# A change to a kernel

A Trainium2 kernel in Tile for eight cores. Each change is traced through the code before it is run; then its result is given, and at the end why.

## The inputs

From the reference program:

~~~python
kernel_name = 'mk_macaron_d1_jaxref_r8_a8f6b9'
_drawn_inputs = setup_float32
def setup_float32(seed: int=0):
    np.random.seed(seed)
    _w = jnp.asarray
    def _L0_attn_setup():
        import jax, jax.numpy as jnp
        import numpy as np
        B, L = (2, 512)
        D_MODEL, D_INNER, D_STATE, D_CONV, DT_RANK = (128, 256, 16, 4, 64)
        EPS = 1e-05
        key = jax.random.key(0)
        ks = jax.random.split(key, 8)
        s = lambda k, shape, scale=0.02: jax.random.normal(k, shape, jnp.float32) * scale
        A_init = jnp.tile(jnp.arange(1, D_STATE + 1, dtype=jnp.float32), (D_INNER, 1))
        return {'x': jax.random.normal(ks[0], (B, L, D_MODEL), jnp.float32), 'W_in': s(ks[1], (D_MODEL, 2 * D_INNER)), 'conv_w': s(ks[2], (D_INNER, D_CONV), 0.2), 'conv_b': jnp.zeros((D_INNER,), jnp.float32), 'W_x': s(ks[3], (D_INNER, DT_RANK + 2 * D_STATE)), 'W_dt': s(ks[4], (DT_RANK, D_INNER), 0.1), 'b_dt': jnp.full((D_INNER,), -4.6, jnp.float32), 'A_log': jnp.log(A_init), 'D_skip': jnp.ones((D_INNER,), jnp.float32), 'W_out': s(ks[5], (D_INNER, D_MODEL)), 'ln_g': jnp.ones((D_MODEL,), jnp.float32), 'ln_b': jnp.zeros((D_MODEL,), jnp.float32)}
    _L0_attn_in = _L0_attn_setup()
    def _L0_ffn_setup():
        import jax, jax.numpy as jnp
        import numpy as np
        B, S, DIM, FFN, E = (4, 256, 128, 512, 8)
        key = jax.random.key(0)
        k0, k1, k2, k3 = jax.random.split(key, 4)
        scale = 0.02
        return {'hidden_states': jax.random.normal(k0, (B, S, DIM), jnp.float32), 'router_w': jax.random.normal(k1, (DIM, E), jnp.float32) * scale, 'router_b': jnp.zeros((E,), jnp.float32), 'w1': jax.random.normal(k2, (E, DIM, 2 * FFN), jnp.float32) * scale, 'w2': jax.random.normal(k3, (E, FFN, DIM), jnp.float32) * scale}
    _L0_ffn_in = _L0_ffn_setup()
    _d = {'L0_attn_x': _L0_attn_in['x'], 'L0_attn_W_in': _L0_attn_in['W_in'], 'L0_attn_conv_w': _L0_attn_in['conv_w'], 'L0_attn_conv_b': _L0_attn_in['conv_b'], 'L0_attn_W_x': _L0_attn_in['W_x'], 'L0_attn_W_dt': _L0_attn_in['W_dt'], 'L0_attn_b_dt': _L0_attn_in['b_dt'], 'L0_attn_A_log': _L0_attn_in['A_log'], 'L0_attn_D_skip': _L0_attn_in['D_skip'], 'L0_attn_W_out': _L0_attn_in['W_out'], 'L0_attn_ln_g': _L0_attn_in['ln_g'], 'L0_attn_ln_b': _L0_attn_in['ln_b'], 'L0_ffn_router_w': _L0_ffn_in['router_w'], 'L0_ffn_router_b': _L0_ffn_in['router_b'], 'L0_ffn_w1': _L0_ffn_in['w1'], 'L0_ffn_w2': _L0_ffn_in['w2']}
    _x0 = _d['L0_attn_x']
    _d['L0_attn_x'] = jax.random.normal(jax.random.fold_in(jax.random.key(0), 1), (2, 1024, 128), dtype=_x0.dtype)
    del _x0
    return _d
def setup_float32(seed=0):
    import zlib
    import numpy as np
    out = dict(_drawn_inputs(seed))
    spreads = {'L0_attn_conv_b': (0.0, 0.1),
     'L0_attn_b_dt': (-4.599999904632568, 0.6),
     'L0_attn_D_skip': (1.0, 0.2),
     'L0_attn_ln_g': (1.0, 0.2),
     'L0_attn_ln_b': (0.0, 0.1),
     'L0_ffn_router_b': (0.0, 0.8)}
    factors = {'L0_attn_W_x': 8.0,
     'L0_attn_W_dt': 8.0,
     'L0_attn_A_log': 8.0,
     'L0_ffn_router_w': 8.0,
     'L0_ffn_w1': 8.0,
     'L0_ffn_w2': 8.0}
    for name, (base, spread) in spreads.items():
        noise = np.random.default_rng([zlib.crc32(name.encode()), seed]).standard_normal(out[name].shape)
        drawn = base * np.exp(spread * noise) if base else spread * noise
        out[name] = jnp.asarray(drawn.astype(out[name].dtype))
    for name, factor in factors.items():
        out[name] = (out[name] * factor).astype(out[name].dtype)
    return out
def setup_inputs():
    return {k: jnp.asarray(v).astype(jnp.bfloat16) for k, v in setup_float32(0).items()}
~~~

## The kernel

This version passes the check below. Lines that stand in the diff are not repeated here, as marked.

~~~python
import concourse.bass as bass
from concourse import mybir
from concourse.libnrt import (
    PhysicalAddress,
    get_dma_mask_from_physical,
    logical_to_physical_core_id,
)
from concourse.kernels.custom_comms.operand import DstId, remote_transfer
F32 = mybir.dt.float32
F16 = mybir.dt.float16
BF = mybir.dt.bfloat16
U32 = mybir.dt.uint32
I32 = mybir.dt.int32
ACTF = mybir.ActivationFunctionType
ALU = mybir.AluOpType
POOL = mybir.EngineType.Pool
PEE = mybir.EngineType.PE
P = 128
T = 256
NE = 8
S = 16
SH = 8
BL = 64
NOV = 3
NB = NE + NOV
SLOTS = NB * BL
NG = NE // 2 + NOV
# ... lines 28 to 33 stand in the diff
        "L0_attn_A_log": (("core_b", "hbm"), None),
    }
def phys_of(arm, rank):
    base = arm.logical - arm.logical % 8
    return logical_to_physical_core_id(base + rank, arm.node_id_4, trn_type="TRN2")
def engines(ps, pds, per):
    taken, out = 0, []
    for pd in pds:
        free = get_dma_mask_from_physical(ps, pd) & ~taken
        mine = [e for e in range(ENG) if free >> e & 1][:per]
        assert len(mine) == per
        m = sum(1 << e for e in mine)
        taken |= m
        out.append(m)
    return out
def send(tcc, arm, moves, sem, per):
    ps = arm.pa.phys
    pds = [phys_of(arm, r) for r, _, _ in moves]
    masks = engines(ps, pds, per)
    tr = []
    for (r, src, dst), pd, m in zip(moves, pds, masks):
        pa = PhysicalAddress.from_phys(pd)
        tr.append(
            remote_transfer(
                dst_ids=[DstId(rid=pa.rid, pnc=pa.pnc)],
                dma_engine_mask=m,
                remote_sem=sem.sem,
                src=src,
                dst=dst,
            )
        )
    tcc.remote_dma_fused(tr)
def kernel(tc, ins, outs):
    nc = tc.nc
    with (
# ... lines 69 to 75 stand in the diff
    V, A, G, PE, SP = nc.vector, nc.scalar, nc.gpsimd, nc.tensor, nc.sync
    full = lambda t: t[tuple(slice(None) for _ in t.shape)]
    g = lambda k: full(ins["L0_attn_" + k])
    r = lambda k: full(ins["L0_ffn_" + k])
    out = full(outs[0])
    def st(name, shape, dt=F16):
        return sb.tile(shape, dt, name=name)
    def psum(name):
        return tc.tile_pool(name=name, bufs=1, space=bass.MemoryType.PSUM)
# ... lines 85 to 97 stand in the diff
        SP.dma_start(out=w1[:, e:e + 2, :], in_=r("w1")[e:e + 2].rearrange("e p f -> p e f"))
    for e in range(0, NE, 2):
        SP.dma_start(out=w2[:, e:e + 2], in_=r("w2")[e:e + 2].rearrange("e (p k) d -> p e k d", k=4))
    w_in = st("w_in", [P, 512], BF)
    SP.dma_start(out=w_in[:], in_=g("W_in"))
    cw = st("cw", [P, 256, 4], BF)
    SP.dma_start(out=cw[:], in_=g("conv_w").partition_broadcast(P))
    w_x = st("w_x", [P, 2, 96], BF)
    SP.dma_start(out=w_x[:], in_=g("W_x").rearrange("(h p) c -> p h c", p=P))
    w_dt = st("w_dt", [64, 256], BF)
    SP.dma_start(out=w_dt[:], in_=g("W_dt"))
    a_log = st("a_log", [P, SH], BF)
    for hf in range(2):
        SP.dma_start(out=a_log[hf * 64:(hf + 1) * 64, :], in_=g("A_log")[:, hf * SH:(hf + 1) * SH])
    w_out = st("w_out", [P, 2, P], BF)
    SP.dma_start(out=w_out[:], in_=g("W_out").rearrange("(h p) c -> p h c", p=P))
    vecs = st("vecs", [2, 3, P], BF)
    for i, k in enumerate(("conv_b", "b_dt", "D_skip")):
        SP.dma_start(out=vecs[:, i, :], in_=g(k).rearrange("(h p) -> h p", p=P))
    ln_g = st("ln_g", [P, P], BF)
# ... lines 118 to 131 stand in the diff
    iota8 = st("iota8", [P, NE], U32)
    G.iota(iota8[:], pattern=[[1, NE]], base=0, channel_multiplier=0)
    e64 = st("e64", [P, 2, NE])
    G.iota(e64[:, 0, :], pattern=[[BL, NE]], base=0, channel_multiplier=0, **imprecise)
# ... lines 136 to 144 stand in the diff
    G.iota(iota3[:], pattern=[[1, NOV]], base=0, channel_multiplier=0, **imprecise)
# ... lines 146 to 153 stand in the diff
    halo = st("halo", [2, 2, 2, P])
    dtA = st("dtA", [P, 4, T], F32)
    UA = st("UA", [P, 4, 2, 64])
    BA = st("BA", [P, 4, 2, S])
# ... lines 158 to 208 stand in the diff
        mi = rot.tile([P, 2, 8], U32, name="mi")
        oh = rot.tile([P, 2, NE], F16, name="oh")
        for j in range(2):
            V.max(mx[:, j, :], lg[:, j, :])
        for j in range(2):
# ... lines 214 to 235 stand in the diff
        for tgt, base in ((cs, False), (cq, True)):
            for j in range(2):
                if base:
                    mm(tgt[:, j, :], ones16[:], e64[:, 0, :], True, False)
# ... lines 240 to 245 stand in the diff
        V.tensor_scalar(ov[:], cnt, (1.0 - 1e-3) / BL, RM, ALU.mult, ALU.add)
        V.tensor_tensor_scan(out=inc[:], data0=nrm8[:], data1=ov[:], initial=0.0, op0=ALU.add, op1=ALU.add)
        V.scalar_tensor_tensor(out=dd[:], in0=ov[:], scalar=float(-BL), in1=dconst[:], op0=ALU.mult, op1=ALU.add)
        V.scalar_tensor_tensor(out=dd[:], in0=inc[:], scalar=float(BL), in1=dd[:], op0=ALU.mult, op1=ALU.add)
        gq = rot.tile([P, 2, NE], F32, name="gq")
        V.scalar_tensor_tensor(out=gq[:], in0=cs, scalar=float(BL), in1=dd[:].unsqueeze(1).to_broadcast([P, 2, NE]),
                               op0=ALU.is_ge, op1=ALU.mult)
        V.tensor_tensor(out=gq[:], in0=cq, in1=gq[:], op=ALU.add)
        V.tensor_tensor(out=gq[:], in0=gq[:], in1=oh[:], op=ALU.mult)
# ... lines 255 to 262 stand in the diff
        ef = rot.tile([1, NOV], F32, name="ef")
# ... lines 264 to 290 stand in the diff
            else:
                w = w1[:, bass.ds(ev[b - NE], 1), half * 512:(half + 1) * 512].rearrange("p a f -> p (a f)")
            return w.rearrange("p (m k) -> p k m", k=4)[:, k, :]
        def w2_of(b, k):
            if b < NE:
                return w2[:, b, k, :]
            return w2[:, bass.ds(ev[b - NE], 1), k, :].rearrange("p a d -> p (a d)")
        hh = rot.tile([P, NB, 4, BL], F16, name="hh", bufs=1)
        def up(step):
            qs = [bank(), bank()]
            n = len(step) * 256
            for half in range(2):
                for i, b in enumerate(step):
                    for k in range(4):
                        c = (4 * i + k) * BL
                        yield lambda c=c, b=b, half=half, k=k: mm(
                            qs[half][:, c:c + BL], w1_of(b, half, k), xs[:, b * BL:(b + 1) * BL])
            def evac():
                sa = rot.tile([P, 512], F16, name="sa")
                A.activation(sa[:, 0:n], qs[0][:, 0:n], ACTF.Silu)
# ... lines 311 to 316 stand in the diff
                f()
        def mix(main, side, every):
            n = 0
            for f in main:
                f()
                n += 1
                if n % every == 0:
                    f2 = next(side, None)
                    if f2 is not None:
                        f2()
        def chain(*steps):
            for s_ in steps:
# ... lines 329 to 362 stand in the diff
        def bb():
# ... lines 364 to 384 stand in the diff
        for arm in tc.SwitchCoreId([POOL], n=256):
# ... lines 386 to 398 stand in the diff
                mm(pc[:, h * 512 + sft:h * 512 + T], Wk[:, k, h * P:(h + 1) * P], xT[:, 0:T - sft], k == 3, False)
        hT = st("hT", [P, 4])
        ph = acc()
# ... lines 402 to 413 stand in the diff
            A.activation(xc[:, h, :], pc[:, h * 512:h * 512 + T], ACTF.Silu, bias=cols[:, 0, h:h + 1])
        A.activation(sz[:].rearrange("p a b -> p (a b)"), pz[:, 0:512], ACTF.Silu)
        A.preload_act_table_set(LNEXP)
        pd = acc()
        for h in range(2):
            mm(pd[0:96, 0:T], w_x[:, h, :], xc[:, h, :], h == 0, h == 1)
        dbl = st("dbl", [96, T])
        V.tensor_copy(dbl[:], pd[0:96, 0:T])
        pB = acc()
        for j in range(2):
            for h in range(2):
                mm(pB[:, j * S:(j + 1) * S], xc[:, h, j * P:(j + 1) * P], w_x[:, h, 64:80], h == 0, h == 1)
        BT = st("BT", [P, 2, S])
        V.tensor_copy(BT[:].rearrange("p a b -> p (a b)"), pB[:, 0:2 * S])
        for arm in tc.SwitchCoreId([POOL], n=256):
            rank = arm.logical % 8
            q, die = rank % 4, rank & 4
# ... lines 431 to 437 stand in the diff
        lx = st("lx", [P, 2, T], F32)
# ... lines 439 to 476 stand in the diff
            rank = arm.logical % 8
            q, die = rank % 4, rank & 4
            for hf in range(2):
                send(tcc, arm, [(die + p, dt[(p % 2) * 64:(p % 2) * 64 + 64, p // 2, :],
                                 dtA[hf * 64:hf * 64 + 64, q, :]) for p in range(4)], s_dt, 4)
        make_bd(1, 0)
        for arm in tc.SwitchCoreId([POOL], n=256):
            rank = arm.logical % 8
            q, die = rank % 4, rank & 4
            send(tcc, arm, [(die + p, UT[:, p].rearrange("p j c -> p (j c)"), UA[:, q].rearrange("p j c -> p (j c)"))
# ... lines 487 to 535 stand in the diff
            send(tcc, arm, [(die + p, ys[:, p, :], Y[(q % 2) * 64:(q % 2) * 64 + 64, q // 2, :]) for p in range(4)], s_y, 4)
# ... lines 537 to 551 stand in the diff
                                   op0=ALU.subtract, op1=ALU.mult)
        for j in range(2):
# ... lines 554 to 561 stand in the diff
    xlo = st("xlo", [P, 2, P])
    with tc.collective(replica_groups=[list(range(8))], sems=7,
                       shared_outs=[halo[:], dtA[:], UA[:], BA[:], CA[:], Y[:], fin[:]]) as tcc:
        s_halo, s_dt, s_u, s_b, s_c, s_y, s_fin = tcc.sems
        ffn([x_sb], lambda j: x_sb[:, j, :], lambda j: x_sb[:, j, :], lambda j: x1[:, j, :], "1", BF)
# ... lines 567 to 573 stand in the diff
                send(tcc, arm, [(0, x3[:].rearrange("p a b -> p (a b)"), fin[:, rank].rearrange("p a b -> p (a b)"))], s_fin, 8)
            else:
                tcc.wait_inc(s_fin, 7 * 8, acquire=[fin[:]])
        of = out.rearrange("b (c p j) d -> p (b c) (j d)", c=4, p=P)
        SP.dma_start(out=of[:, 0], in_=x3[:].rearrange("p j d -> p (j d)"))
        SP.dma_start(out=of[:, 1:4], in_=fin[:, 1:4].rearrange("p q j d -> p q (j d)"))
        A.dma_start(out=of[:, 4:8], in_=fin[:, 4:8].rearrange("p q j d -> p q (j d)"))
~~~

## The check

Each version is built for the chip and then run in the instruction-level simulator with its race detector on. The run must end, and the outputs must be finite and agree with the reference within bounds. A version can fail by a data race, a semaphore race, a deadlock, NaN or inf, wrong values, a read of memory that it has not written, or a refusal by the build. The simulator fills memory that was never written with NaN and refuses most reads of bytes that still belong to an earlier tile. Tile gives a tile its slot at its first write; tiles of one tag take their slots in the order in which the code first writes them, while other ready work may be reordered; a deadlock over slots is found when the kernel is built.

## Change 1, to the kernel above

~~~diff
--- before.py
+++ after.py
@@ -28,6 +28,7 @@
 ENG = 16
 RM = 12582912.0
 ACTE = mybir.EngineType.Activation
+DVEE = mybir.EngineType.DVE
 def input_shard_spec():
     return {
         "L0_attn_x": ("core_a", ("core_b", "hbm"), None),
@@ -69,7 +70,7 @@
         tc.tile_pool(name="sb", bufs=1) as sb,
         tc.tile_pool(name="rot", bufs=3) as rot,
         tc.tile_pool(name="dr", bufs=1, space=bass.MemoryType.DRAM) as dr,
-        tc.manual_schedule(engines={ACTE, POOL}),
+        tc.manual_schedule(engines={ACTE, POOL, PEE, DVEE}),
     ):
         build(tc, nc, ins, outs, sb, rot, dr)
 def build(tc, nc, ins, outs, sb, rot, dr):
@@ -85,13 +86,13 @@
     def mm(o, l, x, a=True, z=True):
         PE.matmul(o, lhsT=l, rhs=x, start=a, stop=z)
     LNEXP = "natural_log_exp_and_others"
-    A.preload_act_table_set(LNEXP)
     x_sb = st("x_sb", [P, 2, P], BF)
     SP.dma_start(out=x_sb[:], in_=g("x")[0].rearrange("(p j) d -> p j d", j=2))
     rw = st("rw", [P, NE], BF)
     A.dma_start(out=rw[:], in_=r("router_w"))
     rb = st("rb", [P, NE], BF)
     A.dma_start(out=rb[:], in_=r("router_b").partition_broadcast(P))
+    A.preload_act_table_set(LNEXP)
     w1 = st("w1", [P, NE, 1024], BF)
     w2 = st("w2", [P, NE, 4, P], BF)
     for e in range(0, NE, 2):
@@ -118,14 +119,21 @@
     SP.dma_start(out=ln_g[:], in_=g("ln_g").partition_broadcast(P))
     ln_b = st("ln_b", [P, P], BF)
     SP.dma_start(out=ln_b[:], in_=g("ln_b").partition_broadcast(P))
+    imprecise = dict(allow_small_or_imprecise_dtypes=True)
     ones16 = st("ones16", [P, P])
     V.memset(ones16[:], 1.0)
+    fill = st("fill", [P, 256])
+    V.memset(fill[:], 0.0)
     eps = st("eps", [P, 1], F32)
     V.memset(eps[:], 1e-5)
-    imprecise = dict(allow_small_or_imprecise_dtypes=True)
+    nrm8 = st("nrm8", [P, NE], F32)
+    V.memset(nrm8[:], -RM)
     id16 = st("id16", [P, P])
     G.affine_select(out=id16[:], in_=ones16[:], pattern=[[-1, P]], compare_op=ALU.is_equal,
                     fill=0.0, base=0, channel_multiplier=1)
+    dconst = st("dconst", [P, NE], F32)
+    G.iota(dconst[:], pattern=[[-BL, NE]], base=NE * BL - BL, channel_multiplier=0, **imprecise)
+    V.tensor_scalar(dconst[:], dconst[:], BL * RM, None, ALU.add)
     U16 = st("U16", [P, P])
     G.affine_select(out=U16[:], in_=ones16[:], pattern=[[1, P]], compare_op=ALU.is_gt,
                     fill=0.0, base=0, channel_multiplier=-1)
@@ -136,9 +144,6 @@
     G.memset(e64[:, 1, :], -BL / 2)
     G.affine_select(out=e64[:], in_=e64[:], pattern=[[0, 2], [0, NE]], compare_op=ALU.is_equal,
                     fill=0.0, base=0, channel_multiplier=1)
-    dconst = st("dconst", [P, NE], F32)
-    G.iota(dconst[:], pattern=[[-BL, NE]], base=NE * BL - BL, channel_multiplier=0, **imprecise)
-    V.tensor_scalar(dconst[:], dconst[:], BL * RM, None, ALU.add)
     iotaS = st("iotaS", [P, SLOTS])
     G.iota(iotaS[:], pattern=[[1, SLOTS]], base=0, channel_multiplier=0, **imprecise)
     iota3 = st("iota3", [1, NOV], F32)
@@ -146,8 +151,6 @@
     slotp = st("slotp", [P, NG], F32)
     G.iota(slotp[:, 0:4], pattern=[[P, 4]], base=0, channel_multiplier=1, **imprecise)
     G.iota(slotp[:, 4:NG], pattern=[[BL, NOV]], base=NE * BL, channel_multiplier=1, **imprecise)
-    nrm8 = st("nrm8", [P, NE], F32)
-    V.memset(nrm8[:], -RM)
     ysb = st("ysb", [P, NG, P])
     V.memset(ysb[:, 4:NG, :], 0.0)
     rcs = st("rcs", [P, 1, NE], F32)
@@ -158,51 +161,64 @@
     CA = dr.tile([S, 4, T], F16, name="CA")
     Y = st("Y", [P, 2, T])
     fin = st("fin", [P, 8, 2, P], BF)
+    V.memset(halo[:], 0.0)
     V.memset(fin[:], 0.0)
-    V.memset(halo[:], 0.0)
-    def stats(src, tag, sd=False):
-        stt = rot.tile([P, 2, 6], F32, name="st" + tag)
-        mv = rot.tile([P, 2, 2], F32, name="mv" + tag)
-        for j in range(2):
-            V.bn_stats(stt[:, j, :], src(j))
-        for j in range(2):
-            V.bn_aggr(mv[:, j, :], stt[:, j, :])
+    def warm(us, tile_):
+        for _ in range(int(us * 3.5)):
+            mm(tile_[:, 0:256], ones16[:], fill[:])
+    def rstd(mv, tag, sd=False):
         rs = rot.tile([P, 2, 2], F32, name="rs" + tag)
         A.activation(rs[:, 0, :], mv[:, :, 1], ACTF.Ln, bias=eps[:])
         if sd:
             A.activation(rs[:, 1, :], rs[:, 0, :], ACTF.Exp, scale=0.5)
         A.activation(rs[:, 0, :], rs[:, 0, :], ACTF.Exp, scale=-0.5)
-        return mv, rs[:, 0, :], rs[:, 1, :]
-    def ffn(*args):
+        return rs[:, 0, :], rs[:, 1, :]
+    def stats(src, tag, mid=(None, None)):
+        sb_ = rot.tile([P, 2, 6], F32, name="st" + tag)
+        mv = rot.tile([P, 2, 2], F32, name="mv" + tag)
+        for j in range(2):
+            V.bn_stats(sb_[:, j, :], src(j))
+            if mid[j]:
+                mid[j]()
+        for j in range(2):
+            V.bn_aggr(mv[:, j, :], sb_[:, j, :])
+        return mv
+    def ffn(*args, **kw):
         with psum("psf") as ps:
-            ffn_body(ps, *args)
-    def ffn_body(ps, parts, src, res, dst, tag, xdt):
+            ffn_body(ps, *args, **kw)
+    def ffn_body(ps, parts, src, res, dst, tag, xdt, mid=(None, None)):
         def bank():
             return ps.tile([P, 512], F32, name="q" + tag, bufs=6)
         def acc():
             return ps.tile([P, 512], F32, name="acc" + tag, bufs=2)
-        if tag == "1":
+        first = tag == "1"
+        np_ = len(parts)
+        xT = rot.tile([P, np_, T], xdt, name="xT" + tag, bufs=1)
+        pts = [bank() for _ in parts]
+        warm(1.6 if first else 1.4, pts[0])
+        if first:
             pr = acc()
             mm(pr[:, 0:NE], ones16[:], rw[:])
-            V.tensor_copy(rcs[:, 0, :], pr[:, 0:NE])
-        xT = rot.tile([P, len(parts), T], xdt, name="xT" + tag, bufs=1)
-        mv, rs, sd = stats(src, "f", True)
-        for i, part in enumerate(parts):
-            pt = bank()
+        for part, pt in zip(parts, pts):
             for j in range(2):
                 mm(pt[:, j * P:(j + 1) * P], part[:, j, :], id16[:])
-            (V.tensor_copy if i == len(parts) - 1 else A.copy)(xT[:, i, :], pt[:, 0:T])
+        for i in range(np_ - 1):
+            A.copy(xT[:, i, :], pts[i][:, 0:T])
+        mv = stats(src, "f", mid)
+        rs, sd = rstd(mv, "f", True)
+        if first:
+            V.tensor_copy(rcs[:, 0, :], pr[:, 0:NE])
         kk = rot.tile([P, 2, NE], F32, name="kk")
         kb = rot.tile([P, 2, NE], F32, name="kb")
         V.tensor_tensor(out=kk[:], in0=rcs[:].to_broadcast([P, 2, NE]), in1=mv[:, :, 0:1].to_broadcast([P, 2, NE]), op=ALU.mult)
+        V.tensor_copy(xT[:, np_ - 1, :], pts[-1][:, 0:T])
         V.tensor_tensor(out=kb[:], in0=rb[:].unsqueeze(1).to_broadcast([P, 2, NE]), in1=sd.unsqueeze(2).to_broadcast([P, 2, NE]), op=ALU.mult)
         V.tensor_tensor(out=kk[:], in0=kb[:], in1=kk[:], op=ALU.subtract)
-        nmr = rot.tile([P, 2], F32, name="nmr")
-        V.scalar_tensor_tensor(out=nmr[:], in0=mv[:, :, 0], scalar=-1.0, in1=rs, op0=ALU.mult, op1=ALU.mult)
         pl = acc()
-        for j in range(2):
-            for i in range(len(parts)):
-                mm(pl[:, j * NE:(j + 1) * NE], xT[:, i, j * P:(j + 1) * P], rw[:], i == 0, i == len(parts) - 1)
+        warm(0.3, pl)
+        for j in range(2):
+            for i in range(np_):
+                mm(pl[:, j * NE:(j + 1) * NE], xT[:, i, j * P:(j + 1) * P], rw[:], i == 0, i == np_ - 1)
         lg = rot.tile([P, 2, NE], F32, name="lg")
         V.tensor_tensor(out=lg[:], in0=pl[:, 0:2 * NE].rearrange("p (j e) -> p j e", j=2), in1=kk[:], op=ALU.add)
         mx = rot.tile([P, 2, 8], F32, name="mx")
@@ -214,22 +230,11 @@
             V.max_index(mi[:, j, :], mx[:, j, :], lg[:, j, :])
         V.tensor_tensor(out=oh[:], in0=iota8[:].unsqueeze(1).to_broadcast([P, 2, NE]),
                         in1=mi[:, :, 0:1].to_broadcast([P, 2, NE]), op=ALU.is_equal)
-        xn = rot.tile([P, 2, P], F16, name="xn")
-        for j in range(2):
-            A.activation(xn[:, j, :], src(j), ACTF.Identity, bias=nmr[:, j:j + 1], scale=rs[:, j:j + 1])
-        nmx = rot.tile([P, 2], F32, name="nmx")
-        ex = rot.tile([P, 2, NE], F32, name="ex")
-        sm = rot.tile([P, 2], F32, name="sm")
-        mp = rot.tile([P, 2], F32, name="mp")
-        G.tensor_tensor(out=nmx[:], in0=mx[:, :, 0], in1=rs, op=ALU.mult)
-        G.tensor_scalar(nmx[:], nmx[:], -1.0, None, ALU.mult)
-        for j in range(2):
-            A.activation(ex[:, j, :], lg[:, j, :], ACTF.Exp, bias=nmx[:, j:j + 1], scale=rs[:, j:j + 1], accum_out=sm[:, j:j + 1])
-        A.preload_act_table_set("silu_and_others")
         pk = acc()
         cs = pk[:, 0:2 * NE].rearrange("p (j e) -> p j e", j=2)
         cq = pk[:, 2 * NE:4 * NE].rearrange("p (j e) -> p j e", j=2)
         cnt = pk[:, 4 * NE:5 * NE]
+        warm(0.8, pk)
         mm(cnt, ones16[:], e64[:, 1, :], True, False)
         mm(cnt, ones16[:], oh[:, 0, :], False, False)
         mm(cnt, ones16[:], oh[:, 1, :], False, True)
@@ -240,6 +245,19 @@
                 if j:
                     mm(tgt[:, j, :], ones16[:], oh[:, 0, :], not base, False)
                 mm(tgt[:, j, :], U16[:], oh[:, j, :], not base and not j, True)
+        nmr = rot.tile([P, 2], F32, name="nmr")
+        nmx = rot.tile([P, 2], F32, name="nmx")
+        V.scalar_tensor_tensor(out=nmr[:], in0=mv[:, :, 0], scalar=-1.0, in1=rs, op0=ALU.mult, op1=ALU.mult)
+        V.scalar_tensor_tensor(out=nmx[:], in0=mx[:, :, 0], scalar=-1.0, in1=rs, op0=ALU.mult, op1=ALU.mult)
+        xn = rot.tile([P, 2, P], F16, name="xn")
+        for j in range(2):
+            A.activation(xn[:, j, :], src(j), ACTF.Identity, bias=nmr[:, j:j + 1], scale=rs[:, j:j + 1])
+        ex = rot.tile([P, 2, NE], F32, name="ex")
+        sm = rot.tile([P, 2], F32, name="sm")
+        mp = rot.tile([P, 2], F32, name="mp")
+        for j in range(2):
+            A.activation(ex[:, j, :], lg[:, j, :], ACTF.Exp, bias=nmx[:, j:j + 1], scale=rs[:, j:j + 1], accum_out=sm[:, j:j + 1])
+        A.preload_act_table_set("silu_and_others")
         ov = rot.tile([P, NE], F32, name="ov")
         inc = rot.tile([P, NE], F32, name="inc")
         dd = rot.tile([P, NE], F32, name="dd")
@@ -255,8 +273,20 @@
         pos = rot.tile([P, 2], F32, name="pos")
         V.reduce_sum(pos[:], gq[:], axis=mybir.AxisListType.X)
         OH = rot.tile([P, 2, SLOTS], F16, name="OH", bufs=1)
-        for j in range(2):
-            V.tensor_scalar(OH[:, j, :], iotaS[:], pos[:, j:j + 1], None, ALU.is_equal)
+        cuts = ((0, 256), (256, SLOTS))
+        for lo, hi in cuts:
+            for j in range(2):
+                V.tensor_scalar(OH[:, j, lo:hi], iotaS[:, lo:hi], pos[:, j:j + 1], None, ALU.is_equal)
+        p16 = rot.tile([P, 2], F16, name="p16")
+        A.copy(p16[:], pos[:])
+        xs = rot.tile([P, SLOTS], F16, name="xs", bufs=1)
+        ga, gb = bank(), bank()
+        warm(1.3, ga)
+        for gx, (lo, hi) in zip((ga, gb), cuts):
+            for j in range(2):
+                mm(gx[:, 0:hi - lo], xn[:, j, :], OH[:, j, lo:hi], j == 0, j == 1)
+        V.tensor_copy(xs[:, 0:256], ga[:, 0:256])
+        A.copy(xs[:, 256:], gb[:, 0:SLOTS - 256])
         eq = rot.tile([1, NOV, NE], F32, name="eq")
         V.tensor_tensor(out=eq[:], in0=inc[0:1, :].unsqueeze(1).to_broadcast([1, NOV, NE]),
                         in1=iota3[:].unsqueeze(2).to_broadcast([1, NOV, NE]), op=ALU.is_le)
@@ -264,27 +294,18 @@
         V.reduce_sum(ef[:], eq[:], axis=mybir.AxisListType.X)
         ei = rot.tile([1, NOV], I32, name="ei")
         V.tensor_scalar(ei[:], ef[:], float(NE - 1), None, ALU.min)
-        xs = rot.tile([P, SLOTS], F16, name="xs", bufs=1)
-        HS = SLOTS // 2
-        ga, gb = bank(), bank()
-        for gx, lo in ((ga, 0), (gb, HS)):
-            for j in range(2):
-                mm(gx[:, 0:HS], xn[:, j, :], OH[:, j, lo:lo + HS], j == 0, j == 1)
-        V.tensor_copy(xs[:, 0:HS], ga[:, 0:HS])
-        A.copy(xs[:, HS:], gb[:, 0:HS])
-        p16 = rot.tile([P, 2], F16, name="p16")
-        V.tensor_copy(p16[:], pos[:])
+        V.reciprocal(mp[:], sm[:])
+        V.tensor_scalar(mp[:], mp[:], 0.5, None, ALU.mult)
         ppb = acc()
         for j in range(2):
             mm(ppb[:, j * P:(j + 1) * P], p16[:, j:j + 1].to_broadcast([P, P]), id16[:])
         posb = rot.tile([P, T], F16, name="posb")
         A.copy(posb[:], ppb[:, 0:T])
         OT = rot.tile([P, NG, T], F16, name="OT", bufs=1)
-        for q in range(NG):
+        for q in range(4):
             G.tensor_scalar(OT[:, q, :], posb[:], slotp[:, q:q + 1], None, ALU.is_equal)
-        _, ev = nc.values_load_multi_w_load_instructions(
-            ei[:], engines=[PEE], min_val=0, max_val=NE - 1,
-            skip_runtime_bounds_check_because="clamped to 0..7 above")
+        ot_left = [4, 5, 6]
+        ev = []
         def w1_of(b, half, k):
             if b < NE:
                 w = w1[:, b, half * 512:(half + 1) * 512]
@@ -311,6 +332,9 @@
                 b0 = step[0]
                 V.tensor_tensor(out=hh[:, b0:b0 + len(step)].rearrange("p b k t -> p (b k t)"), in0=qs[1][:, 0:n],
                                 in1=sa[:, 0:n], op=ALU.mult)
+                if ot_left:
+                    q = ot_left.pop(0)
+                    V.tensor_scalar(OT[:, q, :], posb[:], slotp[:, q:q + 1], None, ALU.is_equal)
             yield evac
         def run(gen):
             for f in gen:
@@ -329,34 +353,37 @@
                 yield from up(s_)
         side = chain((8, 9), (10,))
         run(up((0, 1)))
+        _, vals = nc.values_load_multi_w_load_instructions(
+            ei[:], engines=[PEE], min_val=0, max_val=NE - 1,
+            skip_runtime_bounds_check_because="clamped to 0..7 above")
+        ev.extend(vals)
         for s_ in ((2, 3), (4, 5), (6, 7)):
             mix(up(s_), side, 2)
         run(side)
         A.preload_act_table_set(LNEXP)
-        yb = [acc(), acc()]
+        ya, yd_, yc = acc(), acc(), bank()
         def down(blocks):
             for b in blocks:
                 if b < 6:
-                    o = yb[0][BL * (b % 2):BL * (b % 2) + BL, b // 2 * P:b // 2 * P + P]
+                    o = ya[BL * (b % 2):BL * (b % 2) + BL, b // 2 * P:b // 2 * P + P]
                 elif b < NE:
-                    o = yb[1][BL * (b % 2):BL * (b % 2) + BL, 0:P]
+                    o = yc[BL * (b % 2):BL * (b % 2) + BL, 0:P]
                 else:
-                    o = yb[1][0:BL, (b - NE + 1) * P:(b - NE + 2) * P]
+                    o = yd_[0:BL, (b - NE) * P:(b - NE + 1) * P]
                 for k in range(4):
                     yield lambda b=b, k=k, o=o: mm(o, hh[:, b, k, :], w2_of(b, k), k == 0, k == 3)
         side = down((8, 9, 10))
-        mix(down(range(8)), side, 2)
+        run(down((0, 1, 2, 3)))
+        mix(down((4, 5)), side, 2)
+        mix(down((6, 7)), side, 2)
         run(side)
-        V.tensor_copy(ysb[:, 0:3, :].rearrange("p a b -> p (a b)"), yb[0][:, 0:384])
-        A.copy(ysb[:, 3, :], yb[1][:, 0:P])
-        A.copy(ysb[0:BL, 4:NG, :].rearrange("p a b -> p (a b)"), yb[1][0:BL, P:(NOV + 1) * P])
-        V.reciprocal(mp[:], sm[:])
-        V.tensor_scalar(mp[:], mp[:], 0.5, None, ALU.mult)
+        V.tensor_copy(ysb[:, 0:3, :].rearrange("p a b -> p (a b)"), ya[:, 0:384])
+        V.tensor_copy(ysb[:, 3, :], yc[:, 0:P])
+        A.copy(ysb[0:BL, 4:NG, :].rearrange("p a b -> p (a b)"), yd_[0:BL, 0:NOV * P])
         py = [bank(), bank()]
         for j in range(2):
             for q in range(NG):
                 mm(py[j][:, 0:P], OT[:, q, j * P:(j + 1) * P], ysb[:, q, :], q == 0, q == NG - 1)
-        for j in range(2):
             V.scalar_tensor_tensor(out=dst(j), in0=py[j][:, 0:P], scalar=mp[:, j:j + 1], in1=res(j),
                                    op0=ALU.mult, op1=ALU.add)
     def mixer(ps):
@@ -364,21 +391,21 @@
             return ps.tile([P, 1024], F32, name="bb", bufs=3)
         def acc():
             return ps.tile([P, 512], F32, name="acc", bufs=2)
-        Wk = st("Wk", [P, 4, 256])
-        for k in range(4):
-            G.tensor_tensor(out=Wk[:, k, :], in0=w_in[:, 0:256], in1=cw[:, :, k], op=ALU.mult)
         pv = acc()
         for i in range(3):
             mm(pv[:, 2 * i:2 * i + 2], vecs[:, i, :], id16[0:2, 0:2])
         cols = st("cols", [P, 3, 2], F32)
-        V.tensor_copy(cols[:].rearrange("p a b -> p (a b)"), pv[:, 0:6])
+        Wk = st("Wk", [P, 4, 256])
+        for k in (3, 2, 1, 0):
+            G.tensor_tensor(out=Wk[:, k, :], in0=w_in[:, 0:256], in1=cw[:, :, k], op=ALU.mult)
         I2 = st("I2", [P, 64])
         G.tensor_tensor(out=I2[:], in0=id16[:, 0:64], in1=id16[:, 64:128], op=ALU.add)
         Aneg = st("Aneg", [P, SH], F32)
+        xn2 = st("xn2", [P, 2, P])
+        mvb = stats(lambda j: x1[:, j, :], "b")
+        V.tensor_copy(cols[:].rearrange("p a b -> p (a b)"), pv[:, 0:6])
+        rsb, _ = rstd(mvb, "b")
         A.activation(Aneg[:], a_log[:], ACTF.Exp)
-        G.tensor_scalar(Aneg[:], Aneg[:], -1.0, None, ALU.mult)
-        xn2 = st("xn2", [P, 2, P])
-        mvb, rsb, _ = stats(lambda j: x1[:, j, :], "b")
         A.preload_act_table_set("silu_and_others")
         for j in (1, 0):
             V.tensor_scalar(xn2[:, j, :], x1[:, j, :], mvb[:, j, 0:1], rsb[:, j:j + 1], ALU.subtract, ALU.mult)
@@ -386,13 +413,19 @@
             rank = arm.logical % 8
             slot = 0 if (rank % 4) != 3 else 1
             send(tcc, arm, [((rank & 4) + ((rank + 1) & 3), xn2[P - 2:P, :, :], halo[:, slot, :, :])], s_halo, 8)
+        G.tensor_scalar(Aneg[:], Aneg[:], -1.0, None, ALU.mult)
         tcc.wait_inc(s_halo, 8, acquire=[halo[:]])
+        x1b = st("x1b", [P, 2, P], F32)
+        for j in range(2):
+            G.tensor_tensor(out=x1b[:, j, :], in0=x1[:, j, :], in1=ln_b[:], op=ALU.add)
         pt = bb()
-        for j in range(2):
+        warm(1.8, pt)
+        for j in (1, 0):
             mm(pt[:, j:T:2], xn2[:, j, :], id16[:])
         xT = st("xT", [P, T])
         V.tensor_copy(xT[:], pt[:, 0:T])
         pc = bb()
+        warm(0.4, pc)
         for h in range(2):
             for k in (3, 2, 1, 0):
                 sft = 3 - k
@@ -402,12 +435,12 @@
         for j in range(2):
             mm(ph[:, j:4:2], halo[:, 0, j, :], id16[0:2, 0:2])
         V.tensor_copy(hT[:], ph[:, 0:4])
+        pz = bb()
+        for h in range(2):
+            mm(pz[:, h * T:(h + 1) * T], w_in[:, 256 + h * P:256 + (h + 1) * P], xT[:])
         for h in range(2):
             for k in range(3):
                 mm(pc[:, h * 512:h * 512 + 3 - k], Wk[:, k, h * P:(h + 1) * P], hT[:, k + 1:4], False, k == 2)
-        pz = bb()
-        for h in range(2):
-            mm(pz[:, h * T:(h + 1) * T], w_in[:, 256 + h * P:256 + (h + 1) * P], xT[:])
         xc = st("xc", [P, 2, T])
         sz = st("sz", [P, 2, T])
         for h in range(2):
@@ -431,7 +464,9 @@
             send(tcc, arm, [(die + p, BT[:].rearrange("p j c -> p (j c)"), BA[:, q].rearrange("p j c -> p (j c)"))
                             for p in range(4)], s_b, 4)
             send(tcc, arm, [(die + p, dbl[80:96, :], CA[:, q, :]) for p in range(4)], s_c, 4)
+        tcc.wait_inc(s_b, 16, acquire=[BA[:]])
         pdt = bb()
+        warm(0.2, pdt)
         for h in range(2):
             mm(pdt[:, h * 512:h * 512 + T], w_dt[:, h * P:(h + 1) * P], dbl[0:64, :])
         xm = st("xm", [P, 2, T], F32)
@@ -439,38 +474,36 @@
         dt = st("dt", [P, 2, T], F32)
         u = st("u", [P, 2, T])
         UT = st("UT", [P, 4, 2, 64])
-        pu = bb()
-        puv = pu[:, 0:512].rearrange("p (q j c) -> p q j c", q=4, j=2)
+        pu = [acc(), acc()]
+        warm(1.5, pu[0])
         for h in range(2):
             V.tensor_scalar(xm[:, h, :], pdt[:, h * 512:h * 512 + T], cols[:, 1, h:h + 1], 30.0, ALU.add, ALU.min)
         for h in range(2):
             A.activation(lx[:, h, :], xm[:, h, :], ACTF.Exp)
             A.activation(lx[:, h, :], lx[:, h, :], ACTF.Ln, bias=1.0)
+        yd = st("yd", [P, 2, T])
+        def skip(h):
+            V.scalar_tensor_tensor(out=yd[:, h, :], in0=xc[:, h, :], scalar=cols[:, 2, h:h + 1], in1=sz[:, h, :],
+                                   op0=ALU.mult, op1=ALU.mult)
+        skip(0)
         for h in range(2):
             V.scalar_tensor_tensor(out=dt[:, h, :], in0=pdt[:, h * 512:h * 512 + T], scalar=cols[:, 1, h:h + 1],
                                    in1=lx[:, h, :], op0=ALU.add, op1=ALU.max)
-        for h in range(2):
             V.tensor_tensor(out=u[:, h, :], in0=dt[:, h, :], in1=xc[:, h, :], op=ALU.mult)
+        for h in range(2):
+            puv = pu[h][:, 0:256].rearrange("p (q j c) -> p q j c", q=2, j=2)
             for j in range(2):
-                mm(puv[:, 2 * h:2 * h + 2, j, :], u[:, h, j * P:(j + 1) * P], id16[:])
-            (V.tensor_copy if h else A.copy)(UT[:, 2 * h:2 * h + 2], puv[:, 2 * h:2 * h + 2])
-        tcc.wait_inc(s_b, 16, acquire=[BA[:]])
-        tcc.wait_inc(s_c, 16, acquire=[CA[:]])
-        Cb = st("Cb", [P, SH, 4 * T])
-        for sl in range(SH):
-            for hf in range(2):
-                SP.dma_start(out=Cb[hf * 64:(hf + 1) * 64, sl, :],
-                             in_=CA[sl + SH * hf, :, :].rearrange("q t -> (q t)").partition_broadcast(64))
+                mm(puv[:, :, j, :], u[:, h, j * P:(j + 1) * P], id16[:])
+            (V.tensor_copy if h else A.copy)(UT[:, 2 * h:2 * h + 2], puv)
+        skip(1)
         B8 = BA[:].rearrange("p q j c -> p (q j) c")
         U8 = UA[:].rearrange("p q j c -> p (q j) c")
-        Bds = []
+        Bds = [st(f"Bd{sl}", [P, 8, 2, P]) for sl in range(SH)]
         def make_bd(sl, c):
             G.affine_select(out=Bds[sl][:, 4 * c:4 * c + 4],
                             in_=B8[:, 4 * c:4 * c + 4, sl:sl + SH + 1:SH].unsqueeze(3).to_broadcast([P, 4, 2, P]),
                             pattern=[[0, 4], [0, 2], [-1, P]], compare_op=ALU.is_equal, fill=0.0, base=0,
                             channel_multiplier=1)
-        for sl in range(SH):
-            Bds.append(st(f"Bd{sl}", [P, 8, 2, P]))
         make_bd(0, 0)
         make_bd(0, 1)
         for arm in tc.SwitchCoreId([POOL], n=256):
@@ -487,49 +520,86 @@
                             for p in range(4)], s_u, 4)
         tcc.wait_inc(s_dt, 32, acquire=[dtA[:]])
         tcc.wait_inc(s_u, 16, acquire=[UA[:]])
+        tcc.wait_inc(s_c, 16, acquire=[CA[:]])
         make_bd(1, 1)
         for sl in range(2, SH):
             make_bd(sl, 0)
             make_bd(sl, 1)
-        yd = st("yd", [P, 2, T])
-        for h in range(2):
-            V.scalar_tensor_tensor(out=yd[:, h, :], in0=xc[:, h, :], scalar=cols[:, 2, h:h + 1], in1=sz[:, h, :],
-                                   op0=ALU.mult, op1=ALU.mult)
-        x1b = st("x1b", [P, 2, P], F32)
-        for j in range(2):
-            G.tensor_tensor(out=x1b[:, j, :], in0=x1[:, j, :], in1=ln_b[:], op=ALU.add)
+        Cb = st("Cb", [P, SH, 4 * T])
+        for sl in range(SH):
+            for hf in range(2):
+                SP.dma_start(out=Cb[hf * 64:(hf + 1) * 64, sl, :],
+                             in_=CA[sl + SH * hf, :, :].rearrange("q t -> (q t)").partition_broadcast(64))
         dtf = dtA[:].rearrange("p q t -> p (q t)")
-        yacc = [acc(), acc()]
-        hCs = []
+        ys = st("ys", [64, 4, T])
+        pbs, dAs, hss, hCs = {}, {}, {}, {}
+        on_pool = (2, 3, 4)
+        LAST = SH - 1
+        def feed(sl):
+            pbs[sl] = bb()
+            if sl == 0:
+                warm(1.0, pbs[0])
+            for i in range(8):
+                for hf in range(2):
+                    mm(pbs[sl][hf * 64:(hf + 1) * 64, i * P:(i + 1) * P], U8[:, i, :], Bds[sl][:, i, hf, :])
+        def decay(sl):
+            dAs[sl] = rot.tile([P, 4 * T], F16, name="dA")
+            A.activation(dAs[sl][:], dtf, ACTF.Exp, scale=Aneg[:, sl:sl + 1])
+        def scan(sl, a, z):
+            if a == 0:
+                hss[sl] = rot.tile([P, 4 * T], F16, name="hs", bufs=7)
+                hCs[sl] = rot.tile([P, 4 * T], F16, name="hC", bufs=7)
+            V.tensor_tensor_scan(out=hss[sl][:, a:z], data0=dAs[sl][:, a:z], data1=pbs[sl][:, a:z],
+                                 initial=0.0 if a == 0 else hss[sl][:, a - 1:a], op0=ALU.mult, op1=ALU.add)
+        def times_c(sl, a, z):
+            (G if sl in on_pool else V).tensor_tensor(out=hCs[sl][:, a:z], in0=hss[sl][:, a:z], in1=Cb[:, sl, a:z], op=ALU.mult)
         def ysum(sl):
-            cuts = [(0, 512), (512, 1024)] if sl < SH - 1 else [(0, 512), (512, 768), (768, 1024)]
+            cuts = [(0, 512), (512, 1024)] if sl < LAST else [(0, 512), (512, 768), (768, 1024)]
             for a, z in cuts:
                 c = a // 512
-                mm(yacc[c][0:64, a - 512 * c:z - 512 * c], I2[:], hCs[sl][:, a:z], sl == 0, sl == SH - 1 and z % 512 == 0)
-        ys = st("ys", [64, 4, T])
-        for sl in range(SH):
-            last = sl == SH - 1
-            pb = bb()
-            for i in range(8):
-                for hf in range(2):
-                    mm(pb[hf * 64:(hf + 1) * 64, i * P:(i + 1) * P], U8[:, i, :], Bds[sl][:, i, hf, :])
-            dA = rot.tile([P, 4 * T], F16, name="dA")
-            A.activation(dA[:], dtf, ACTF.Exp, scale=Aneg[:, sl:sl + 1])
-            hs = rot.tile([P, 4 * T], F16, name="hs", bufs=7)
-            hC = rot.tile([P, 4 * T], F16, name="hC", bufs=7)
-            pieces = [(0, 1024)] if not last else [(0, 768), (768, 1024)]
-            for a, z in pieces:
-                V.tensor_tensor_scan(out=hs[:, a:z], data0=dA[:, a:z], data1=pb[:, a:z],
-                                     initial=0.0 if a == 0 else hs[:, a - 1:a], op0=ALU.mult, op1=ALU.add)
-                (G if sl in (1, 2, 3, 4, 5) else V).tensor_tensor(out=hC[:, a:z], in0=hs[:, a:z], in1=Cb[:, sl, a:z], op=ALU.mult)
-            hCs.append(hC)
-            if sl >= 2:
-                ysum(sl - 2)
-        for s2 in (6, 7):
-            ysum(s2)
+                mm(yacc[c][0:64, a - 512 * c:z - 512 * c], I2[:], hCs[sl][:, a:z], sl == 0, sl == LAST and z % 512 == 0)
+        for sl in range(3):
+            feed(sl)
+            decay(sl)
+        yacc = [acc(), acc()]
+        scan(0, 0, 1024)
+        feed(3)
+        decay(3)
+        scan(1, 0, 1024)
+        feed(4)
+        decay(4)
+        times_c(0, 0, 1024)
+        ysum(0)
+        scan(2, 0, 1024)
+        feed(5)
+        decay(5)
+        times_c(1, 0, 1024)
+        ysum(1)
+        times_c(2, 0, 1024)
+        scan(3, 0, 1024)
+        feed(6)
+        decay(6)
+        times_c(3, 0, 1024)
+        scan(4, 0, 1024)
+        feed(7)
+        decay(7)
+        times_c(4, 0, 1024)
+        ysum(2)
+        scan(5, 0, 1024)
+        scan(6, 0, 1024)
+        times_c(5, 0, 1024)
+        ysum(3)
+        ysum(5)
+        scan(7, 0, 768)
+        times_c(6, 0, 1024)
+        ysum(4)
+        ysum(6)
+        times_c(7, 0, 768)
+        scan(7, 768, 1024)
+        times_c(7, 768, 1024)
+        ysum(7)
         A.copy(ys[:, 0:2, :].rearrange("p a b -> p (a b)"), yacc[0][0:64, :])
-        A.copy(ys[:, 2, :], yacc[1][0:64, 0:T])
-        V.tensor_copy(ys[:, 3, :], yacc[1][0:64, T:2 * T])
+        V.tensor_copy(ys[:, 2:4, :].rearrange("p a b -> p (a b)"), yacc[1][0:64, :])
         for arm in tc.SwitchCoreId([POOL], n=256):
             rank = arm.logical % 8
             q, die = rank % 4, rank & 4
@@ -537,15 +607,17 @@
         tcc.wait_inc(s_y, 16, acquire=[Y[:]])
         yg = st("yg", [P, 2, T])
         po = bb()
+        warm(1.6, po)
         for j in range(2):
             for h in range(2):
                 mm(po[:, j * 512:j * 512 + P], yd[:, h, j:T:2], w_out[:, h, :], h == 0, False)
         for h in range(2):
             V.tensor_tensor(out=yg[:, h, :], in0=Y[:, h, :], in1=sz[:, h, :], op=ALU.mult)
-        for j in range(2):
-            for h in range(2):
+        for h in range(2):
+            for j in range(2):
                 mm(po[:, j * 512:j * 512 + P], yg[:, h, j:T:2], w_out[:, h, :], False, h == 1)
-        mvc, rsc, _ = stats(lambda j: po[:, j * 512:j * 512 + P], "c")
+        mvc = stats(lambda j: po[:, j * 512:j * 512 + P], "c")
+        rsc, _ = rstd(mvc, "c")
         an = st("an", [P, 2, P], F32)
         for j in range(2):
             V.scalar_tensor_tensor(out=an[:, j, :], in0=po[:, j * 512:j * 512 + P], scalar=mvc[:, j, 0:1], in1=ln_g[:],
@@ -554,8 +626,8 @@
             V.scalar_tensor_tensor(out=x2[:, j, :], in0=an[:, j, :], scalar=rsc[:, j:j + 1], in1=x1b[:, j, :],
                                    op0=ALU.mult, op1=ALU.add)
             A.copy(xhi[:, j, :], x2[:, j, :])
-        for j in range(2):
-            V.tensor_tensor(out=xlo[:, j, :], in0=x2[:, j, :], in1=xhi[:, j, :], op=ALU.subtract)
+    def split(j):
+        V.tensor_tensor(out=xlo[:, j, :], in0=x2[:, j, :], in1=xhi[:, j, :], op=ALU.subtract)
     x1 = st("x1", [P, 2, P], F32)
     x2 = st("x2", [P, 2, P], F32)
     xhi = st("xhi", [P, 2, P], BF)
@@ -567,7 +639,8 @@
         with psum("psm") as ps:
             mixer(ps)
         x3 = st("x3", [P, 2, P], BF)
-        ffn([xhi, xlo], lambda j: x2[:, j, :], lambda j: x2[:, j, :], lambda j: x3[:, j, :], "2", F16)
+        ffn([xhi, xlo], lambda j: x2[:, j, :], lambda j: x2[:, j, :], lambda j: x3[:, j, :], "2", F16,
+            mid=(lambda: split(0), lambda: split(1)))
         for arm in tc.SwitchCoreId([POOL], n=256):
             rank = arm.logical % 8
             if rank:
~~~

### Trace

1. The diff, hunk by hunk.
 - `DVEE` is added, and `manual_schedule` gains `PEE, DVEE`.
 - The table preload moves behind three loads.
 - `fill` [P,256] F16 is new; `nrm8` and `dconst` move up.
 - `warm`, `rstd` and a new `stats` with `mid` appear. `ffn_body` gets `pts`, warm matmuls, and `stats` after the transposes.
 - `nmr`, `nmx`, `xn`, `ex` move behind the `pk` matmuls. `nmx` leaves G for V.
 - `OH` is cut at 256. `p16` goes to A, `OT` is split 4 on G and 3 on V, and `ev` is filled later.
 - The down projection uses `ya`, `yd_`, `yc`.
 - The mixer reorders `Wk`, `cols`, `Aneg`, `x1b`, `pz`, the waits on `s_b` and `s_c`, and `pu` (now two `acc` tiles). The scan loop is unrolled.
 - The end of the mixer turns the `xlo` writes into `def split(j)`, and the second `ffn` call passes `mid=(lambda: split(0), lambda: split(1))`.

2. Warm matmuls and written bits. Counts are `int(us * 3.5)`: 1.6 gives 5, 0.8 gives 2, 0.4 gives 1, 0.2 gives 0. Does the junk survive in `pk`, `pc` or `po`? By the Trainium skill's page on PSUM, a first matmul of a group clears the bits of its whole bank on the quadrants it writes and overwrites its own columns. `mm(cnt, ones16[:], e64[:, 1, :], True, False)` opens `pk`; `k == 3` with `sft` 0 covers all 256 columns of each half of `pc`; `h == 0` opens `po` in each of its two banks. The junk is discarded before every real sum.

3. Slots of `q`, six banks. First writes after `ga`, `gb` run: two for step (0,1), M0(2,3), S0(8,9), M1(2,3), M0(4,5), S1, M1(4,5), M0(6,7), T0(10), M1(6,7), T1. One `up` of two blocks yields 16 matmuls and one evacuation, so each `mix` draws 8 side calls from 17 main calls. S0 and S1 are evacuated at the 17th side call, the first in the third `mix`, before T0 is first written. At M0(6,7) the unevacuated tiles in code order are S0 and S1 only. PE order cannot starve itself of a slot here.

4. Register values. `side = chain((8, 9), (10,))` is a generator, not started before `ev.extend(vals)`; `run(up((0, 1)))` touches blocks 0 and 1 only. So `ev[b - NE]` is first evaluated inside `mix`, when `ev` is filled. `ei` is written on V before the load. The lookup is in order.

5. `OT`, `OH`, `p16`. NG is 7; G writes q 0..3, and the first three evacuations pop 4, 5, 6 out of `ot_left`. All seven planes exist before `py`. The `OH` pieces are 256 and 448 wide, and `gb` holds 512. Slot numbers up to 703 are exact in F16. A's order `p16`, `xs` from `gb`, `posb` matches PE's order `gb`, `ppb`.

6. Scan loop, `bb` with three slots. `feed(0..2)` fill them, `feed(3)` follows `scan(0)`, and `feed(7)` follows `scan(4)`. V's order is scan 0, 1, times 0, scan 2, times 1, scan 3, 4, 5, 6, times 5, scan 7 to 768, times 6, times 7, then the rest of 7. PE's `ysum(2)` waits for G's product of slice 2, which needs only scan 2 and `Cb`. `dA` has three slots and `decay(3)` follows `scan(0)`; the eighth `hs` and `hC` need only `times_c(0)` and `ysum(0)`. No cycle appears. The sums go 0, 1, 2, 3, 5, 4, 6, 7, with the opening at 0 and the closing at 7.

7. Waits on Pool. Each core issues the `s_b` and `s_c` sends before `tcc.wait_inc(s_b, 16, ...)`, and four senders at 4 make 16. `s_c` is awaited after the `s_dt` and `s_u` sends, and the `Cb` loads stand after it in the code. `make_bd(0, 0)` reads `BA` after its wait. No core waits for a send that stands behind its own wait.

8. Moved writer of `xlo`. The removed lines wrote `xlo` at the end of `mixer`, `V.tensor_tensor(out=xlo[:, j, :], in0=x2[:, j, :], in1=xhi[:, j, :], op=ALU.subtract)`. That statement now sits in `split(j)`, run only through `mid`. Who calls `mid`, and when? `stats` does: `V.bn_stats(sb_[:, j, :], src(j))`, then `mid[j]()`. In `ffn_body` the call is `mv = stats(src, "f", mid)`. Does that stand before the first reader?

9. Run `ffn_body` for tag "2" by hand. `parts` is `[xhi, xlo]`, so `np_` is 2 and `pts` has two banks. `warm(1.4, pts[0])` issues 4 matmuls. Then `for part, pt in zip(parts, pts)`: part 0 is `xhi`, written by `A.copy(xhi[:, j, :], x2[:, j, :])`. Part 1 is `xlo`: `mm(pt[:, j * P:(j + 1) * P], part[:, j, :], id16[:])` for j 0 and 1 reads all of `xlo` as the stationary operand. Next `A.copy(xT[:, i, :], pts[i][:, 0:T])` for i 0. Only then does `stats` run and call `split(0)` and `split(1)`.

10. Is there any earlier write to `xlo`? `xlo = st("xlo", [P, 2, P])` only names the tile; the first `ffn` call has the default `mid=(None, None)`, and `build` now defines `split` beside the mixer, which does not call it. No other printed line writes it, and every line from `xlo`'s old writer to the second `ffn` call is printed apart from `x1`/`x2`-style declarations. So in code order the transposes read `xlo` before its first write.

11. Can scheduling rescue this? Dependencies follow the order in which the code issues accesses, so the read precedes the write, and V's write becomes a write after that read. PE is now in manual order too, so its matmuls stay where they stand. The tile does not even have a slot at the read, since a slot comes with the first write. The operand is memory never written. Had the run gone on, NaN filled there would pass through the transposes into `xT[:, 1, :]` and the logits.

12. Weighing. Slots, registers, PSUM groups and waits close. The `xlo` read before its only writer is certain on every schedule and every core. The forecast is a read of unwritten memory; a refusal or deadlock found by the builder because the tile has no slot, or NaN reported instead, are the less likely forms of the same fault.

Verdict before the run: it reads memory that it has not written, or goes out of bounds (chance of passing: 3 in 100).

### Result

The version read memory that it had not written, or went out of bounds.

~~~text
concourse.bass_interp.WorkerFailure: Worker process crashed during simulation: 1 (exit code 1), 2 (exit code 1), 3 (exit code 1), 4 (exit code 1)
Worker 1 raised RuntimeError: Attempt to read data for sbuf tensor xlo_185 (id: 43) accessed memory that's uninitialized
(The other workers' errors are in this exception's `raised`, and on stderr.)
~~~

## Trying a fix

Steps 8 to 11 found this fault. The message names `xlo_185` in SBUF as uninitialized, raised by worker 1; workers 1 to 4 crashed. A repair must issue `split(0)` and `split(1)` before the `part` transposes; moving the `stats` call does that and keeps `mid`.

~~~diff
--- before.py
+++ after.py
@@ -200,4 +200,5 @@
             pr = acc()
             mm(pr[:, 0:NE], ones16[:], rw[:])
+        mv = stats(src, "f", mid)
         for part, pt in zip(parts, pts):
             for j in range(2):
@@ -205,5 +206,4 @@
         for i in range(np_ - 1):
             A.copy(xT[:, i, :], pts[i][:, 0:T])
-        mv = stats(src, "f", mid)
         rs, sd = rstd(mv, "f", True)
         if first:
~~~

Both halves of `xlo` are now written in code before its transposes, so PE waits for V. No instruction, tile or byte is added, and the order within V, PE and A stays the same. `split` waits only for `x2` and A's `xhi`, which need none of the new PE work, so no cycle arises. A second fault in the second `ffn`, the output sends or the omitted lines could still have been hidden by the early stop. Chance of passing: 85 in 100.

The patched version passed the check.

The run confirms that with `stats` above the loop both halves of `xlo` are written before the transposes read them, in the simulator; the patched version was not run on a chip. The patch cures the fault: `mid` stays, and the orders within V, PE and A are unchanged. Calling `split(0)` and `split(1)` before the second `ffn` would also do, but would drop the interleaving with `bn_stats`.

## Why change 1 failed

The rule comes from the check's text: memory must be written before it is read. Tile orders a read and a write of the same bytes as the code issues them, so a write issued later can only follow the read.

In the starting kernel the subtraction stood at the end of `mixer`, before the second `ffn`, and that protected the transposes.

A chip would be harmed too: leftover bytes in place of the low part would enter `xT[:, 1, :]` and the router logits (not run).

The trace in hindsight. The forecast was right, and by the right cause: steps 8 to 10 decided it.

Two side remarks are false. Step 7 is headed "Waits on Pool", yet `wait_inc` as called here executes nothing and itself holds no engine; later accesses of the acquired buffers wait. Step 10 excepts "apart from `x1`/`x2`-style declarations", but `x1 = st("x1", [P, 2, P], F32)`, `x2` and `xhi` are all printed.

The result settles the doubt in step 12: the build accepted the kernel, and the simulator refused the read before any NaN was reported. The patched version keeps the slot, register and scan orders that steps 3 to 6 closed, and it passed.

To carry over. When a change moves a tile's only write into a callback, find where the callback is called and check that this place comes before every read of the tile in code order, for each call that passes the callback.
